# A change to a kernel

A Trainium2 kernel in raw Bass. Each change is traced through the code before it is run; then its result is given, and at the end why.

## The inputs

The reference program's inputs, by name, type and shape:

~~~text
L0_attn_x: float32 [8, 512, 128]
L0_attn_Wq: float32 [128, 128]
L0_attn_bq: float32 [128]
L0_attn_Wk: float32 [128, 128]
L0_attn_bk: float32 [128]
L0_attn_Wv: float32 [128, 128]
L0_attn_bv: float32 [128]
L0_attn_Wo: float32 [128, 128]
L0_attn_bo: float32 [128]
L0_ffn_W1: float32 [8, 128, 512]
L0_ffn_b1: float32 [8, 512]
L0_ffn_W2: float32 [8, 512, 128]
L0_ffn_b2: float32 [8, 128]
L0_ffn_Wr: float32 [128, 8]
L0_ffn_br: float32 [8]
L1_attn_Wq: float32 [128, 128]
L1_attn_Wk: float32 [128, 128]
L1_attn_Wv: float32 [128, 128]
L1_attn_Wo: float32 [128, 128]
L1_ffn_router_w: float32 [16, 128]
L1_ffn_router_b: float32 [16]
L1_ffn_w1: float32 [16, 128, 512]
L1_ffn_b1: float32 [16, 512]
L1_ffn_w2: float32 [16, 512, 128]
L1_ffn_b2: float32 [16, 128]
~~~

## The kernel

This version passes the check below. Parts that the changes do not touch are left out, as marked.

~~~python
from contextlib import ExitStack
import concourse.bass as bass
import numpy as np
from concourse import mybir
ALU = mybir.AluOpType
ACT = mybir.ActivationFunctionType
F32 = mybir.dt.float32
BF16 = mybir.dt.bfloat16
I32 = mybir.dt.int32
U32 = mybir.dt.uint32
AX_X = mybir.AxisListType.X
P = 128
D = 128
BATCHES, SEQ = 8, 512
TOKENS = BATCHES * SEQ
NT = TOKENS // P
GT = SEQ // P
NG = NT // GT
# ... lines 19 to 29 left out
assert CAPACITY == S1 * P and NG * E1 == P
PAIRS = 2 * TOKENS
REGION = TOKENS + S0 * P
PADDING = float(2 ** 20)
SPARE = MOE[0]["tiles"] * S0 * P - PAIRS
ROW = D + 1
WROW = FC * P + FC * D + FC + D
FFN0, ATTN, FFN1, LINATTN = range(4)
SUBLAYERS = [FFN0, ATTN, FFN0, FFN1, LINATTN, FFN1]
# ... lines 39 to 59 left out
BLOCKS = 20
FRONTS = 4
# ... lines 62 to 66 left out
assert SOON <= -(-(KNOWN * GT * P * 2 - E0 * (S0 * P - 1)) // (S0 * P))
def constant_layout():
    at, out = 0, {}
    for name, n in [("ident", P), ("before", P), ("ones", P), ("tokid", NT), ("eoff", E1),
# ... lines 71 to 73 left out
        out[name] = (at, n)
        at += n
    return out, at
def constants():
# ... lines 78 to 86 left out
    put("tokid", np.arange(NT)[None, :] * P + p[:, None])
    put("eoff", np.arange(E1))
    put("region", np.arange(E1) * REGION)
    put("spare", PAIRS + np.arange(BLOCKS)[None, :] * P + p[:, None])
# ... lines 91 to 107 left out
def weight_layout():
    at, out = 0, {}
    for name, n in WEIGHTS:
        out[name] = (at, n)
        at += n
    return out, at
def build(nc, x_in, cst_in, w_in, ex0_in, ex1_in, out):
# ... lines 115 to 118 left out
    with ctx:
        def sb(name, shape, dt=F32):
            return ctx.enter_context(nc.sbuf_tensor(name, shape, dt))
        def sem(name):
            return ctx.enter_context(nc.semaphore(name))
        X = sb("X", [P, NT, D])
        CST = sb("CST", [P, CN])
        WT = sb("WT", [P, WN])
        BST = sb("BST", [P, NT, 6])
        LN = sb("LN", [P, 12, NT])
        MEAN, RSTD = LN[:, 0, :], LN[:, 1, :]
        YC = sb("YC", [P, 2, 2, GT, D])
        GATE = sb("GATE", [P, 2, NT])
# ... lines 132 to 145 left out
        class Carver:
            def __init__(self):
                self.at = 0
            def __call__(self, shape, dt=F32, rows=P):
                n = int(np.prod(shape)) * (2 if dt == BF16 else 4)
                assert n % 4 == 0
                n //= 4
                assert self.at + n <= ARENA, (self.at, n)
                v = arena[0:rows, self.at:self.at + n]
                self.at += n
                if dt != F32:
                    v = v.bitcast(dt)
                names = "abcde"[:len(shape)]
                if len(shape) > 1:
                    v = v.rearrange(f"p ({' '.join(names)}) -> p {' '.join(names)}",
                                    **{k: s for k, s in zip(names[:-1], shape[:-1])})
                return v
        cv = Carver()
        LG = cv([GT, E1])
        TOP = cv([2, GT, 8])
        WHICH = cv([2, GT, 8], U32)
        WF = cv([GT, E1])
        OH = cv([2, GT, E1])
        PL = cv([2, GT, E1])
        MB = cv([2, GT, E1], BF16)
        SUM = cv([NG + 1, E1], BF16)
        SUMF = cv([E1])
        BEST = cv([2, NT])
        PICK = cv([2, NT])
        R1 = cv([20, NT])
        SLOT = cv([2, NT], U32)
        SEG = cv([E0 + NG * E0 + 1])
        SW = cv([5, NG * E0 + 1])
        SC = cv([4])
        ET = cv([1], I32)
        TS = cv([1], I32)
        CNT = cv([E0], I32)
        ET0 = cv([1], I32)
        TS0 = cv([1], I32)
        FULL = cv([E0])
        TAKEN = cv([E0])
        XRB = cv([2, 2, GT, ROW])
        RKB = cv([2, GT * E0])
        shared = cv.at
        XR = cv([2, NT, ROW])
        WE = cv([RING, WROW])
        XP = cv([XRING, MAIN, ROW])
        XPT = cv([PAIR, MAIN * P])
        HT = cv([PAIR, FC, MAIN * P])
        YS = cv([BLOCKS, D])
        ID = cv([BLOCKS], U32)
        KEY = cv([3, E1])
        LOWER = cv([E1, E1])
# ... lines 199 to 204 stand in the diff
        assert cv.at >= behind
        QH = cv([HI_RING, 2, SEQ], BF16)
        KH = cv([HI_RING, 2, SEQ], BF16)
        VA = cv([V_RING * GT, 2, 4, VPAIR])
        MX = cv([2, 4, GT])
        NMB = cv([2, 4 * GT], BF16)
        NMT = cv([8 * GT], BF16)
        OT = cv([SEQ])
        RD = cv([GT, 4, 2])
        AO = cv([GT, D])
        AT = cv([SEQ])
        QF = cv([2, SEQ])
        QT = cv([2, SEQ])
        QR = cv([2, SEQ])
        QP = cv([PARTS, 2, SEQ], BF16)
        cv = Carver()
        cv.at = behind
        LQM = cv([2, SEQ])
        LQE = cv([2, SEQ])
        LQF = cv([2, SEQ])
        LKM = cv([2, GT, D])
        LKE = cv([2, GT, D])
        LKF = cv([2, GT, D])
        LV = cv([2, GT, D + 1])
        BD = cv([2, D + HEADS])
        LRD = cv([2, GT, HEADS])
        LDN = cv([2, GT, HEADS])
        LAO = cv([2, GT, D])
        LAT = cv([2, SEQ])
        FILL = sb("FILL", [P, S1, ROW])
        ones_bf = sb("ones_bf", [P, P], BF16)
        before_bf = sb("before_bf", [P, P], BF16)
        BUFS = [nc.dram_tensor("dispatched0", (E0 * REGION + SPARE, ROW), F32).ap(),
                nc.dram_tensor("dispatched1", (E1 * REGION, ROW), F32).ap(),
                nc.dram_tensor("dispatched2", (E1 * REGION, ROW), F32).ap()]
        YK = nc.dram_tensor("expert_out", (PAIRS + BLOCKS * P, D), F32).ap()
        QKD = nc.dram_tensor("qk_products", (BATCHES, 2, PRODUCTS, P, SEQ), BF16).ap()
        s_rows = [sem(f"rows_in{c}") for c in range(max(XCHUNKS, XRING))]
        s_cst, s_wt = sem("cst_loaded"), sem("weights_loaded")
        s_zero, s_fill0 = sem("zeros_made"), sem("fill_rows_made")
        s_cleared, s_cleared2 = sem("scratch_cleared"), sem("second_scratch_cleared")
        s_dve, s_pool_chain = sem("dve_step"), sem("pool_step")
        s_xs, s_tr, s_xt = sem("xs_ready"), sem("xs_transposed"), sem("xt_ready")
        s_row = sem("rows_copied")
        s_batch = [sem(f"batch_dispatched{u}") for u in range(2)]
        s_stats, s_rk = sem("batch_stats_ready"), sem("ranks_copied")
        s_lg, s_lgc = sem("logits_done"), sem("logits_copied")
        s_gap, s_ex = sem("score_gap_ready"), sem("gap_exp_ready")
        s_id = sem("tile_ids_ready")
        s_sum = sem("choices_summed")
        s_mask, s_rank = sem("chosen_ready"), sem("ranks_done")
        s_counts, s_tiles, s_tails = sem("counts_done"), sem("tiles_ready"), sem("tails_cleared")
        s_sum1, s_counts1, s_late = sem("last_choices_summed"), sem("late_counts_done"), sem("late_tiles_ready")
        s_known, s_soon_counts, s_soon = sem("first_choices_summed"), sem("first_counts_done"), sem("first_tiles_ready")
        s_first = sem("first_rows_dispatched")
        s_slot, s_disp = sem("slots_ready"), sem("rows_dispatched")
        s_we = [sem(f"expert_in{r}") for r in range(RING)]
        s_xpt, s_xpc = sem("tile_transposed"), sem("tile_copied")
        s_h, s_g = sem("hidden_done"), sem("gelu_done")
        s_y, s_yc = sem("y_done"), sem("y_copied")
        s_yo = [sem(f"y_scattered{r}") for r in range(BLOCKS // S0)]
# ... lines 266 to 271 stand in the diff
        s_fn, s_fx, s_ft = sem("route_scale_ready"), sem("route_rows_ready"), sem("route_rows_turned")
        s_fc, s_wr, s_rope_in = sem("route_rows_copied"), sem("router_loaded"), sem("rope_loaded")
        s_st1, s_rs1 = sem("front_stats_ready"), sem("front_rstd_ready")
        s_xs2, s_tr2, s_xt2 = sem("batch_rows_ready"), sem("batch_rows_transposed"), sem("batch_rows_copied")
        s_av0 = sem("av_bank_cleared")
        s_v7, s_d7 = sem("last_variance_ready"), sem("last_deviation_ready")
        s_d0 = sem("first_deviation_ready")
        s_rot0, s_hi0, s_r10 = sem("first_half_roped"), sem("first_hi_half"), sem("first_rest1_half")
        s_mid0, s_lo0 = sem("first_mid_half"), sem("first_lo_half")
        s_va, s_fill = sem("v_copied"), sem("stack_filled")
        s_st = [sem(f"stack_in{r}") for r in range(QK_RING)]
        s_hi_in = [sem(f"upper_stack_in{r}") for r in range(HI_RING)]
        s_nmi = [sem(f"max_rows_in{r}") for r in range(QK_RING)]
        s_e, s_exp = sem("scores_done"), sem("exp_done")
        s_m, s_mr = sem("max_scores_done"), sem("max_done")
        s_nmt = sem("negmax_turned")
        s_av, s_ot = sem("av_done"), sem("av_copied")
        s_tp, s_td = sem("av_transposed"), sem("av_normalised")
        s_ap, s_at, s_op, s_od = sem("ao_transposed"), sem("at_copied"), sem("wo_done"), sem("residual_done")
        s_lq, s_lqe, s_lqf = sem("lin_q_done"), sem("lin_q_exp"), sem("lin_q_ready")
        s_lk, s_lke, s_lkf = sem("lin_kv_done"), sem("lin_k_exp"), sem("lin_k_ready")
        s_lv, s_kv, s_bd = sem("lin_v_ready"), sem("kv_done"), sem("kv_masked")
        s_ln, s_lao, s_la, s_lat = sem("lin_num_done"), sem("lin_out_ready"), sem("lin_out_t"), sem("lin_at_copied")
        s_lo2, s_lres = sem("lin_wo_done"), sem("lin_residual_done")
        s_l1v, s_l1d, s_l1x = sem("lin_variance_ready"), sem("lin_deviation_ready"), sem("lin_rows_ready")
        s_l1t, s_l1c = sem("lin_rows_turned"), sem("lin_rows_copied")
        s_l2v, s_l2d, s_l2x = sem("next_variance_ready"), sem("next_deviation_ready"), sem("next_rows_ready")
        s_l2t, s_l2c = sem("next_rows_turned"), sem("next_rows_copied")
        s_l1m, s_l2m = sem("lin_rows_centred"), sem("next_rows_centred")
        s_root, s_end = sem("last_roots_ready"), sem("last_deviations_ready")
        s_lmin, s_pl = sem("negative_part_ready"), sem("ranks_read")
        block = ctx.enter_context(nc.Block())
        def ffn_of(L):
            return sum(k in (FFN0, FFN1) for k in SUBLAYERS[:L])
        FFNS = [k for k in SUBLAYERS if k in (FFN0, FFN1)]
        def moe_of(f):
            return MOE[0 if FFNS[f] == FFN0 else 1]
        def first_kind(f):
            return sum(k == FFN0 for k in FFNS[:f])
        TILES0 = [sum(moe_of(j)["tiles"] for j in range(f)) for f in range(len(FFNS) + 1)]
        def expert_loads(f, tau):
            return sum(len(range(tau % RING, moe_of(j)["tiles"], RING)) for j in range(f)) + tau // RING + 1
        def row_loads(f, tau):
            before = sum(len(range(tau % XRING, moe_of(j)["tiles"], XRING)) for j in range(f))
# ... lines 316 to 328 left out
        def opens(L):
            return SUBLAYERS[L] == FFN1 and L + 1 < len(SUBLAYERS)
# ... lines 331 to 333 left out
        def sent_for(L):
            n = sum(k in (FFN0, FFN1) and not under_attention(j) for j, k in enumerate(SUBLAYERS[:L + 1]))
            return 16 * 2 * NT * n - 16 * 2 * GT * KNOWN
        def hidden_chunk(S, q):
            return bank(q, 0, S * P)
        def under_attention(L):
            return L > 0 and SUBLAYERS[L - 1] == ATTN
        def prepares(L):
            return SUBLAYERS[L] == FFN0 and L + 1 < len(SUBLAYERS) and SUBLAYERS[L + 1] == ATTN
        def combined_within(L):
            return NG - 2 if prepares(L) or carries(L) else 0
        def carries(L):
            return SUBLAYERS[L] == FFN0 and L + 1 < len(SUBLAYERS) and SUBLAYERS[L + 1] == FFN1
        def hidden_route(L):
            return L > 0
        def buffer_of(L):
            return BUFS[0 if SUBLAYERS[L] == FFN0 else sum(k == FFN1 for k in SUBLAYERS[:L + 1])]
        def tiles_to(b):
            return min(MOE[0]["tiles"], ((b + 1) * GT * P * 2 + E0 * (S0 * P - 1)) // (S0 * P))
        def rows0(L):
            return NG * sum(k in (ATTN, LINATTN) for k in SUBLAYERS[:L])
        def early_tiles(L):
            return SOON if L == 0 else BEGUN if under_attention(L) else 0
        def begin(L):
            return early_tiles(L) if under_attention(L) else 0
        def outputs_of(L, b):
            return max(tiles_to(b), early_tiles(L) + E0 - 1 if early_tiles(L) else 0)
        def start_of(L, b):
            if b >= NG - 2:
                return MOE[0]["tiles"] + 1 + 2 * (b - NG + 2)
            if carries(L):
                return max(tiles_to(b) + 4, early_tiles(L) + E0 + 3 + 2 * b)
            return max(tiles_to(b) + 6, early_tiles(L) + E0 + 4 + 2 * b)
        def place_of(L, b):
            return start_of(L, b) + 5
        def starting(L, c):
            return [b for b in range(NG) if start_of(L, b) == c]
        def early_starting(L, c):
            return [b for b in range(combined_within(L)) if start_of(L, b) == c]
        def placing(L, c):
            return [b for b in range(NG) if place_of(L, b) == c]
        def last_step(L):
            return place_of(L, NG - 1)
        FIRST = start_of(0, 0)
        def load_outputs(eng, L, b):
            f, u = ffn_of(L), b % 2
            src = YK[0:PAIRS, :].rearrange("(k t p) c -> p k t c", k=2, p=P)
            if f * NG + b >= 2:
# ... lines 382 to 387 stand in the diff
        def batch(n):
            return 0 <= n < NG
        class Chain:
            def __init__(self, eng, s):
                self.eng, self.s, self.n = eng, s, 0
            def __call__(self, ins):
                ins.then_inc(self.s, 1)
                self.n += 1
                self.eng.wait_ge(self.s, self.n)
            def many(self, *all_ins):
                for ins in all_ins:
                    ins.then_inc(self.s, 1)
                self.n += len(all_ins)
                self.eng.wait_ge(self.s, self.n)
        @block.sync
        def _(sp):
            xs, n = x_in.rearrange("(t p) d -> p t d", p=P), NT // XCHUNKS
            for c in range(XCHUNKS):
                sp.dma_start(X[:, n * c:n * c + n, :], xs[:, n * c:n * c + n, :]).then_inc(s_rows[c], 16)
                if c == 0:
                    rope = CL["rope_c"][0]
                    sp.dma_start(CST[:, 0:rope], cst_in[:, 0:rope]).then_inc(s_cst, 16)
                    sp.dma_start(WT[:, 0:ROUTER], w_in[:, 0:ROUTER]).then_inc(s_wr, 16)
            sp.dma_start(WT[:, ROUTER:WN], w_in[:, ROUTER:WN]).then_inc(s_wt, 16)
            sp.dma_start(CST[:, rope:CN], cst_in[:, rope:CN]).then_inc(s_rope_in, 16)
            def clear_experts(buf, e, s_done):
                sp.dma_start(buf[e * REGION:e * REGION + CAPACITY, :].rearrange("(p r) c -> p r c", p=P),
                             FILL[:, :, :]).then_inc(s_done, 16)
            sp.wait_ge(s_zero, 1)
            sp.wait_ge(s_fill0, 1)
            for e in range(E1):
                clear_experts(BUFS[1], e, s_cleared)
            for a in range(E0 * REGION, E0 * REGION + SPARE, S0 * P):
                sp.dma_start(BUFS[0][a:a + S0 * P, :].rearrange("(p r) c -> p r c", p=P),
                             FILL[:, 0:S0, :]).then_inc(s_cleared, 16)
            def fetch(L, b):
                load_outputs(sp, L, b)
            def outputs_landed(f, n):
                wait_outputs(sp, f, n)
            def store_queries(b, n):
                sp.dma_start(QKD[b, 0, PARTS * n:PARTS * n + PARTS].rearrange("a r t -> r a t"),
                             QP[:, :, 0, :]).then_inc(s_qd, 16)
            def store_keys(b, n):
                sp.dma_start(QKD[b, 1, PARTS * n:PARTS * n + PARTS].rearrange("a r t -> r a t"),
# ... lines 432 to 455 left out
            def moe(L):
                f = ffn_of(L)
                m, T0 = moe_of(f), TILES0[ffn_of(L)]
                S, tiles, ex = m["S"], m["tiles"], ex_in[SUBLAYERS[L] == FFN1]
# ... lines 460 to 498 left out
                elif soon:
                    for tau in range(RING):
                        expert_in(tau)
                    sp.wait_ge(s_first, 16 * 2 * GT * KNOWN)
                    for tau in range(XRING):
                        rows_in(tau)
                if S == S0:
                    sp.wait_ge(s_tiles, first_kind(f) + 1)
                    for e in range(E0 // 2):
                        end = sp.value_load(CNT[0:1, e:e + 1], min_val=e * REGION, max_val=e * REGION + TOKENS)
                        sp.dma_start(buf[bass.ds(end, S0 * P), :].rearrange("(p r) c -> p r c", p=P),
                                     FILL[:, 0:S0, :]).then_inc(s_tails, 16)
                if not soon:
                    for tau in range(RING):
                        expert_in(tau)
                ahead = soon + under_attention(L)
                for tau in range(RING, ahead):
                    sp.wait_ge(s_yc, T0 + tau - (RING - 1))
                    if not under_attention(L) and tau + XRING - RING < soon:
                        rows_in(tau + XRING - RING)
                    expert_in(tau)
                if S == S0:
                    sp.wait_ge(s_tails, 16 * E0 * (first_kind(f) + 1))
                if under_attention(L):
                    for u in range(2):
                        sp.wait_ge(s_batch[u], 16 * 2 * GT * (NG // 2))
                else:
                    sp.wait_ge(s_disp, sent_for(L))
                if f == 0:
                    sp.wait_ge(s_cleared, CLEARED)
                for tau in range(soon, XRING if not soon else ahead + XRING - RING):
                    rows_in(tau)
                for tau in range(max(ahead, RING), tiles):
                    sp.wait_ge(s_yc, T0 + tau - (RING - 1))
                    rows_in(tau + XRING - RING)
                    expert_in(tau)
                    if prepares(L):
                        first_stacks(tau)
                if prepares(L):
                    sp.wait_ge(s_fill, 2)
                    sp.wait_ge(s_qd, STORES)
                    load_stacks(0)
                if S == S0:
                    for b in (NG - 2, NG - 1):
                        outputs_landed(f, outputs_of(L, b))
                        fetch(L, b)
# ... lines 545 to 551 stand in the diff
            def attention(L):
                def max_rows(G):
                    r = G % QK_RING
                    sp.wait_ge(s_nmt, G + 1)
                    rows = QS[M_ROW:M_ROW + 2, r].rearrange("o h (a t) -> o (h a) t", t=P)
                    for n in range(BLOCKS32):
                        sp.dma_start(rows[:, :, 32 * n:32 * n + 32], NMT[32 * n:32 * n + 32, :]).then_inc(s_nmi[r], 16)
                def store(b):
                    sp.wait_ge(s_lo, b)
                    for n in range(PARTS):
                        store_queries(b, n)
                        store_keys(b, n)
                for G in range(-1, GROUPS):
                    b, g = G // 4, G % 4
                    if HI_RING <= G + 3 < GROUPS:
                        if g == 1:
                            sp.wait_ge(s_qd, STORES * (b + 2))
                        load_stacks(G + 3)
                    if 0 <= G + 1 < GROUPS:
                        max_rows(G + 1)
                    if 0 <= G < E1:
                        clear_experts(BUFS[2], G, s_cleared2)
                    if g == 0 and batch(b + 1):
                        store(b + 1)
            for L, kind in enumerate(SUBLAYERS):
                if kind in (FFN0, FFN1):
                    moe(L)
                elif kind == ATTN:
                    attention(L)
            sp.wait_ge(s_out, 16 * NG)
        @block.gpsimd
        def _(pool):
            nc.gpsimd.memset(FILL[:, :, 0:D], 0.0).then_inc(s_zero, 1)
            chain = Chain(pool, s_pool_chain)
            pool.wait_ge(s_zero, 1)
            pool.memset(FILL[:, :, D:D + 1], PADDING).then_inc(s_fill0, 1)
            pool.wait_ge(s_fill0, 1)
            chain(pool.memset(LN[:, 7, :], -0.5))
            def send(L, t, k):
                first = L == 0 and t < KNOWN * GT
                pool.indirect_dma_start(buffer_of(L), bass.IndirectOffsetOnAxis(ap=SLOT[:, k, t:t + 1], axis=0),
                                        XR[:, k, t, :], None).then_inc(s_first if first else s_disp, 16)
            def moe(L):
# ... lines 595 to 597 left out
                if L == 0:
                    for t in range(NT):
# ... lines 600 to 609 left out
                def scatter(tau):
                    r, at = tau % out_ring(f), tau % out_ring(f) * S
# ... lines 612 to 614 left out
                    for s in range(at, at + size(f, tau)):
                        pool.indirect_dma_start(YK, bass.IndirectOffsetOnAxis(ap=ID[:, s:s + 1], axis=0),
# ... lines 617 to 637 left out
                if carries(L):
                    for n in range(sent, 2 * NT):
                        send_next(n)
            def linear(L):
                f = ffn_of(L + 1)
                def deviation_of(b, s_in, s_out, n):
# ... lines 644 to 649 left out
                    pool.tensor_tensor(a[1], a[9], a[10], ALU.mult).then_inc(s_out, 1)
# ... lines 651 to 658 left out
                for i in range(NG + 2):
                    if batch(i - 2):
                        dispatch(i - 2, 0)
                    if batch(i + 2) and i + 2 >= FRONTS:
                        deviation_of(i + 2, s_l1v, s_l1d, i + 3 - FRONTS)
# ... lines 664 to 717 left out
            def route_rows(L, r):
# ... lines 719 to 724 left out
                for j in range(GT):
                    ins = pool.tensor_scalar(rows[:, 0, j, 0:D], X[:, t0 + j, :], MEAN[:, t0 + j:t0 + j + 1],
# ... lines 727 to 767 left out
            for L, kind in enumerate(SUBLAYERS):
                if kind in (FFN0, FFN1):
                    moe(L)
                elif kind == ATTN:
# ... lines 772 to 775 left out
        def _(act):
# ... lines 777 to 784 left out
            def open_key_part():
                for h in range(2):
                    ins = act.activation(LKM[:, 0, 2 * h:2 * h + 2], FIRST_KV[:, h, :, 0:D], ACT.Relu, scale=-1.0)
                ins.then_inc(s_lmin, 1)
            def front_single(b):
# ... lines 790 to 792 left out
                for j in range(GT):
                    t = b * GT + j
                    ins = act.activation(XS[:, b % 2, j, :], X[:, t, :], ACT.Identity,
                                         bias=LN[:, 8, t:t + 1], scale=RSTD[:, t:t + 1])
                ins.then_inc(s_l1x, 1)
            def scale_rows(b, z):
                act.wait_ge(s_fn, z + b + 1)
                for j in range(GT):
                    t = b * GT + j
                    ins = act.activation(XR[:, 0, t, 0:D], X[:, t, :], ACT.Identity,
                                         bias=LN[:, 8, t:t + 1], scale=RSTD[:, t:t + 1])
# ... lines 804 to 818 left out
            def tile_gelus(f, tau):
                T0, r, S = TILES0[f], tau % RING, size(f, tau)
                func = ACT.Gelu_apprx_tanh if FFNS[f] == FFN0 else ACT.Gelu
# ... lines 822 to 837 left out
            def moe(L):
# ... lines 839 to 852 left out
                def first_rows():
                    act.wait_ge(s_d0, 1)
                    for j in range(GT):
                        ins = act.activation(XS[:, 0, j, :], X[:, j, :], ACT.Identity,
                                             bias=LN[:, 8, j:j + 1], scale=RSTD[:, j:j + 1])
# ... lines 858 to 867 left out
                for c in range(begin(L), last_step(L) + 1 if carries(L) else tiles):
# ... lines 869 to 891 left out
                    for b in range(FRONTS):
                        if SUBLAYERS[L] == FFN1 and front_of(b) == c + 3:
# ... lines 894 to 905 left out
            def attention(L):
# ... lines 907 to 930 left out
                def exp(G, j, k):
# ... lines 932 to 934 left out
                    act.activation(PT[:, G % 2, j, k, :], bank(4 + k % 2),
                                   ACT.Exp, scale=float(1.0 / np.sqrt(HD))).then_inc(s_exp, 1)
# ... lines 937 to 987 left out
            def linear(L):
                f = ffn_of(L + 1)
                def centre(rows, b, s, s_mid, n):
                    act.wait_ge(s, n)
                    for j in range(GT):
                        t = b * GT + j
                        ins = act.activation(rows[:, j, 0:D], X[:, t, :], ACT.Identity, bias=LN[:, 8, t:t + 1])
                    ins.then_inc(s_mid, 1)
                def scale(rows, b, s_mid, s_in, s_out, n):
                    act.wait_ge(s_mid, n)
                    act.wait_ge(s_in, n)
                    for j in range(GT):
                        t = b * GT + j
                        ins = act.activation(rows[:, j, 0:D], rows[:, j, 0:D], ACT.Identity, scale=RSTD[:, t:t + 1])
                    ins.then_inc(s_out, 1)
                def front_centre(b):
                    if b >= FRONTS:
                        act.wait_ge(s_l1t, b - 1)
                        centre(XS[:, b % 2], b, s_l1v, s_l1m, b + 1 - FRONTS)
                def front_scale(b):
                    if b >= FRONTS:
                        scale(XS[:, b % 2], b, s_l1m, s_l1d, s_l1x, b + 1 - FRONTS)
                    elif b >= 2:
# ... lines 1011 to 1017 left out
                def negative_parts(b):
# ... lines 1019 to 1023 left out
                    act.activation(LQM[:, u], bank(1), ACT.Relu, scale=-1.0).then_inc(s_lmin, 1)
# ... lines 1025 to 1028 left out
                    act.activation(LKM[:, u], kv[:, :, 0:D], ACT.Relu, scale=-1.0).then_inc(s_lmin, 1)
                def exps(b):
                    u = b % 2
                    act.wait_ge(s_lmin, 2 * b + 2)
                    act.activation(LQE[:, u], LQM[:, u], ACT.Exp, scale=-1.0).then_inc(s_lqe, 1)
                    act.activation(LKE[:, u], LKM[:, u], ACT.Exp, scale=-1.0).then_inc(s_lke, 1)
# ... lines 1035 to 1043 left out
                def batch_scale(r):
# ... lines 1045 to 1047 left out
                    scale(XR[:, 0, r * GT:r * GT + GT], r, s_l2m, s_l2d, s_l2x, min(r + 1, ROOTS))
# ... lines 1049 to 1051 left out
                        act.wait_ge(s_lg, NG * f + r)
                    act.activation(XT[:, 1, :], bank(0), ACT.Copy).then_inc(s_l2c, 1)
                def second_rows(r):
                    act.wait_ge(s_l2x, r + 1)
                    act.activation(XR[:, 1, r * GT:r * GT + GT, 0:D], XR[:, 0, r * GT:r * GT + GT, 0:D], ACT.Copy)\
                       .then_inc(s_row, 1)
                def first_exps():
                    act.wait_ge(s_lmin, 1)
                    act.activation(LKE[:, 0], LKM[:, 0], ACT.Exp, scale=-1.0).then_inc(s_lke, 1)
                    act.wait_ge(s_lq, 1)
                    act.activation(LQM[:, 0], bank(1), ACT.Relu, scale=-1.0).then_inc(s_lmin, 1)
                    act.wait_ge(s_lmin, 2)
                    act.activation(LQE[:, 0], LQM[:, 0], ACT.Exp, scale=-1.0).then_inc(s_lqe, 1)
                first_exps()
                front_rows(1)
                for i in range(NG + 1):
                    if batch(i - 1):
                        if i - 1 >= ROOTS:
                            last_root(i - 1)
                        batch_centre(i - 1)
                    if batch(i + 1):
                        negative_parts(i + 1)
                    if batch(i - 1):
                        batch_scale(i - 1)
                    if batch(i + 1):
                        exps(i + 1)
                    if batch(i - 1):
                        batch_rows(i - 1)
                    if batch(i + 2):
                        front_centre(i + 2)
                    if batch(i):
                        out_rows(i)
                    if batch(i + 2):
                        front_scale(i + 2)
                    if batch(i - 1):
                        second_rows(i - 1)
                    if batch(i + 2):
                        front_rows(i + 2)
            for L, kind in enumerate(SUBLAYERS):
                if kind in (FFN0, FFN1):
                    moe(L)
                elif kind == ATTN:
                    attention(L)
                else:
# ... lines 1096 to 1101 stand in the diff
        def _(pe):
            pe.wait_ge(s_cst, 16)
            def rank_tokens(out, b, E, n):
                pe.wait_ge(s_mask, n)
                m_ = MB[:, b % 2].rearrange("p a b -> p (a b)")[:, 0:GT * E]
                pe.matmul(out, before_bf[:, :], m_, start=True, stop=False)
                for j in range(GT - 1):
                    pe.matmul(out[:, E * (j + 1):E * GT].rearrange("p (a b) -> p a b", b=E), ones_bf[:, :],
                              m_[:, E * j:E * j + E].unsqueeze(1).to_broadcast((P, GT - 1 - j, E)),
                              start=False, stop=False)
                pe.matmul(out.rearrange("p (a b) -> p a b", b=E), ones_bf[:, :],
                          SUM[:, b, 0:E].unsqueeze(1).to_broadcast((P, GT, E)), start=False, stop=True)\
                  .then_inc(s_rank, 1)
            def count_first(L, out):
                pe.wait_ge(s_known, first_kind(ffn_of(L)) + 1)
                pe.matmul(out.rearrange("p (a b) -> p a b", b=E0), ones_bf[:, :],
                          SUM[:, 1:KNOWN + 1, 0:E0], start=True, stop=True).then_inc(s_soon_counts, 1)
            def route(L):
                E = E0
                wr = wt("r0")
                def turn_rows(b):
                    pe.wait_ge(s_fx, b + 1)
                    if b >= 2:
                        pe.wait_ge(s_fc, b - 1)
                    for j in range(GT):
                        mm = pe.transpose(bank(b % 2, P * j, P * j + P), XR[:, 0, b * GT + j, 0:D], ident)
                    mm.then_inc(s_ft, 1)
                def logits(b):
                    u = b % 2
                    pe.wait_ge(s_fc, b + 1)
                    if b >= 2:
                        pe.wait_ge(s_lgc, b - 1)
                    for j in range(GT):
                        mm = pe.matmul(bank(2 + u, E * j, E * j + E), XT[:, u, P * j:P * j + P], wr,
                                       start=True, stop=True)
                    mm.then_inc(s_lg, 1)
                def ranks(b):
                    rank_tokens(bank(4 + b % 2, 0, GT * E), b, E, b + 1)
                turn_rows(0)
                pe.wait_ge(s_wr, 16)
                logits(0)
                ranks(0)
                turn_rows(1)
# ... lines 1145 to 1286 left out
            def attention(L):
# ... lines 1288 to 1318 left out
                def weigh(G, k):
                    q, o = G // 2, G % 2
                    if k == 0:
# ... lines 1322 to 1324 left out
                        elif o == 0:
# ... lines 1326 to 1560 left out
            for L, kind in enumerate(SUBLAYERS):
                if kind in (FFN0, FFN1):
                    moe(L)
                elif kind == ATTN:
# ... lines 1565 to 1568 left out
        def _(dve):
            chain = Chain(dve, s_dve)
            def group_stats(t0):
                for j in range(GT):
                    ins = dve.bn_stats(BST[:, bass.ds(t0 + j, 1), :].rearrange("p a b -> p (a b)"),
                                       X[:, bass.ds(t0 + j, 1), :].rearrange("p a b -> p (a b)"))
                return ins
            def gather(g, b, k):
                if k == 0:
                    dve.wait_ge(s_yin[b % 2], 32 * (NG // 2 * g + b // 2 + 1))
                for j in range(GT):
                    t = b * GT + j
                    ins = dve.scalar_tensor_tensor(out=X[:, t, :], in0=YC[:, b % 2, k, j, :],
                                                   scalar=GATE[:, k, t:t + 1], in1=X[:, t, :],
                                                   op0=ALU.mult, op1=ALU.add)
                if k == 0:
                    chain(ins)
                else:
                    ins.then_inc(s_comb, 1)
                    dve.wait_ge(s_comb, NG * g + b + 1)
# ... lines 1589 to 1653 left out
            def normalise(L, i, u, *waits):
                for s, n in waits:
                    dve.wait_ge(s, n)
                for j in range(GT):
                    t = i * (2 * GT) + (GT * u + j)
                    ins = dve.tensor_scalar(XS[:, u, j, :], X[:, bass.ds(t, 1), :].rearrange("p a b -> p (a b)"),
# ... lines 1660 to 1745 left out
            def route(L):
# ... lines 1747 to 1757 left out
                dve.tensor_copy(before_bf[:, :], cst("before"))
# ... lines 1759 to 1768 left out
                for b in range(NG):
# ... lines 1770 to 1773 left out
                    elif b == KNOWN - 1:
# ... lines 1775 to 1780 left out
                    elif b + 1 < NG:
# ... lines 1782 to 1819 left out
            def even_gates(f):
                gates = shares(f)
                for k in range(2):
                    chain(dve.tensor_scalar(GATE[:, k, :], gates[k], 0.5, None, ALU.mult))
            def moe(L):
# ... lines 1825 to 1836 left out
                elif E == E1:
# ... lines 1838 to 1846 left out
                    for k in range(2):
                        chain(dve.scalar_tensor_tensor(out=GATE[:, k, :], in0=r[17 + k], scalar=0.5, in1=r[15],
# ... lines 1849 to 1881 left out
                fronts = range(FRONTS if E == E1 else 0)
                tile_in(begin(L))
                tile_in(begin(L) + 1)
                for c in range(begin(L) + 1, last_step(L) + 1 if carries(L) else tiles + 1):
                    if c + 1 < tiles:
                        tile_in(c + 1)
                    for b in fronts:
                        if front_of(b) == c:
                            gather(f, b, 0)
                        if front_of(b) == c - 1 and L + 1 < len(SUBLAYERS):
                            moments(b)
                    if prepares(L):
                        for b in early_starting(L, c):
                            gather(f, b, 0)
                    if carries(L):
# ... lines 1897 to 1899 left out
                        for b in starting(L, c):
                            gather(f, b, 0)
# ... lines 1902 to 1904 left out
                        tile_out(c - 1)
                    if prepares(L):
                        for b in early_starting(L, c):
                            gather(f, b, 1)
                            group_stats(b * GT).then_inc(s_st1, 1)
                        if c == FIRST + 1:
                            dve.wait_ge(s_st1, 1)
                            chain.many(*[dve.bn_aggr(LN[:, 0:10:9, t], BST[:, t, :]) for t in range(GT)])
                            inverse_deviation(0, s_d0)
                        if c == FIRST + 4:
                            rope(0, 0)
                            rope(0, 1)
                        if c == FIRST + 5:
                            rope(0, 2)
                            rope(0, 3)
                            first_add(0)
                        if c == FIRST + 6:
                            values_front(0)
                        if c == FIRST + 7:
                            first_rest(0)
                            first_add(1)
                        if c == FIRST + 9:
                            first_low(0)
                            first_rest(1)
                        if c == FIRST + 11:
                            first_low(1)
                    if E == E1 and c == 3:
                        late_table()
                    for b in fronts:
                        if front_of(b) == c:
                            gather(f, b, 1)
                        if front_of(b) == c - 1 and L + 1 < len(SUBLAYERS):
                            inverse_deviation(b)
                    if carries(L):
                        for b in starting(L, c - 1):
                            inverse_deviation(b)
                        for b in starting(L, c - 4):
                            chosen_out(b, E1, n + b)
                            if b == NG - 1:
                                add_chosen(b, E1, n + b).then_inc(s_sum1, 1)
                            else:
                                chain(add_chosen(b, E1, n + b))
                        for b in starting(L, c):
# ... lines 1948 to 1957 stand in the diff
                    if k == 1:
                        group_stats(b * GT).then_inc(s_st1, 1)
                def norm_front(b):
                    normalise(L, b // 2, b % 2, (s_rs1, b))
                def maxima(G, j, w):
                    n = 2 * j + w
                    head, a = n // GT, n % GT
                    dve.wait_ge(s_m, 8 * G + n + 1)
                    dve.tensor_reduce(MX[:, G % 2, head:4:2, a],
                                      PS[:, 1024 * w:1024 * w + 1024].rearrange("p (a b) -> p a b", a=2),
                                      AX_X, ALU.max).then_inc(s_mr, 1)
                def negmax(G):
                    mx = MX[:, G % 2].rearrange("p a b -> p (a b)")
                    dve.wait_ge(s_mr, 8 * G + 8)
                    chain(dve.tensor_scalar(NMB[:, 0, :], mx, -1.0, None, ALU.mult))
                    chain(dve.scalar_tensor_tensor(out=NMB[:, 1, :], in0=mx, scalar=-1.0, in1=NMB[:, 0, :],
                                                   op0=ALU.mult, op1=ALU.subtract))
                    if G > 0:
                        dve.wait_ge(s_nmi[(G - 1) % QK_RING], 16 * BLOCKS32 * ((G - 1) // QK_RING + 1))
                    dve.transpose(NMT[:, :], NMB.rearrange("p k c -> p (k c)")).then_inc(s_nmt, 1)
                def normalised(q):
                    sums = bank(7).rearrange("p (a j w) -> p a j w", a=GT, j=4)[:, :, :, 0:VCOLS]\
                                  .rearrange("p a j (o r) -> p a j o r", o=2)
                    heads = AO.rearrange("p a (q o j d) -> p a j q o d", q=2, o=2, j=4)[:, :, :, q % 2]
                    dve.wait_ge(s_tp, q + 1)
                    chain(dve.reciprocal(RD[:, :, :, :], sums[:, :, :, :, HD]))
                    if q % 2 == 0 and q >= 2:
                        dve.wait_ge(s_ap, q // 2)
                    for o in range(2):
                        ins = dve.tensor_tensor(heads[:, :, :, o], sums[:, :, :, o, 0:HD],
                                                RD[:, :, :, o].unsqueeze(3).to_broadcast((P, GT, 4, HD)), ALU.mult)
                    ins.then_inc(s_td, 1)
                def residual(b):
                    dve.wait_ge(s_op, b + 1)
                    xb = X[:, b * GT:b * GT + GT, :]
                    dve.tensor_tensor(xb, bank(7).rearrange("p (a b) -> p a b", a=GT), xb, ALU.add)\
                       .then_inc(s_od, 1)
                    dve.wait_ge(s_od, b + 1)
                    chain(dve.tensor_tensor(xb, xb, wt("bo").unsqueeze(1).to_broadcast((P, GT, D)), ALU.add))
                    group_stats(b * GT).then_inc(s_stats, 1)
                def last_rows():
                    b, u = NG - 1, (NG - 1) % 2
                    a = [LN[:, k, b * GT:b * GT + GT] for k in range(12)]
# ... lines 2001 to 2010 left out
                    for j in range(GT):
                        t = b * GT + j
                        ins = dve.tensor_scalar(XRB[:, u, 0, j, 0:D], X[:, t, :], MEAN[:, t:t + 1], RSTD[:, t:t + 1],
# ... lines 2014 to 2084 left out
            def linear(L):
# ... lines 2086 to 2122 left out
                def residual(b):
                    xb = X[:, b * GT:b * GT + GT, :]
                    dve.wait_ge(s_lo2, b + 1)
                    dve.tensor_tensor(xb, bank(7).rearrange("p (a b) -> p a b", a=GT), xb, ALU.add)\
# ... lines 2127 to 2157 left out
                for i in range(NG + 1):
                    if batch(i):
                        by_head(i)
                    if batch(i + 2) and i + 2 >= FRONTS:
                        gather(f - 1, i + 2, 0)
                        gather(f - 1, i + 2, 1)
# ... lines 2164 to 2168 left out
                    if i == 0:
                        moments(FRONTS - 1)
                        inverse_deviation(FRONTS - 1)
# ... lines 2172 to 2179 left out
            for L, kind in enumerate(SUBLAYERS):
                if kind in (FFN0, FFN1):
                    moe(L)
                elif kind == ATTN:
# ... lines 2184 to 2235 left out
~~~

## The check

Each version is built for the chip and then run in the instruction-level simulator with its race detector on. The run must end, and the outputs must be finite and agree with the reference within bounds. A version can fail by a data race, a semaphore race, a deadlock, NaN or inf, wrong values, a read of memory that it has not written, or a refusal by the build. The simulator fills memory that was never written with NaN and refuses most reads of bytes that still belong to an earlier tile.

## Change 1, to the kernel above

~~~diff
--- before.py
+++ after.py
@@ -199,6 +199,10 @@
         behind = cv.at
         cv = Carver()
         cv.at = shared
+        YL = cv([NG - FRONTS, 2, GT, D])
+        assert cv.at <= shared + 2 * NT * ROW
+        cv = Carver()
+        cv.at = shared
         QS = cv([QK_RING, 4, SEQ], BF16)
         KS = cv([QK_RING, 4, SEQ], BF16)
         PT = cv([2, 4, GT, SEQ])
@@ -266,6 +270,8 @@
         s_yin = [sem(f"y_gathered{u}") for u in range(2)]
         s_comb = sem("group_combined")
         s_out = sem("out_stored")
+        s_lasts = [sem(f"last_y_gathered{n}") for n in range(2)]
+        s_weighed = sem("last_y_weighed")
         s_proj, s_rope, s_rot = sem("projected"), sem("rope_read"), sem("qk_roped")
         s_hi, s_r1, s_mid, s_lo = sem("hi_part"), sem("rest1"), sem("mid_part"), sem("lo_part")
         s_qd = sem("qk_parts_stored")
@@ -382,6 +388,13 @@
                 eng.wait_ge(s_comb, f * NG + b - 1)
             for k in range(2):
                 eng.dma_start(YC[:, u, k], src[:, k, b * GT:b * GT + GT, :]).then_inc(s_yin[u], 16)
+        def load_last(eng, b):
+            src = YK[0:PAIRS, :].rearrange("(k t p) c -> p k t c", k=2, p=P)
+            if b < NG - 2:
+                eng.wait_ge(s_comb, (len(FFNS) - 1) * NG + b - 1)
+            landed = s_lasts[b - (NG - 2)] if b >= NG - 2 else s_yin[b % 2]
+            for k in range(2):
+                eng.dma_start(YL[:, b - FRONTS, k], src[:, k, b * GT:b * GT + GT, :]).then_inc(landed, 16)
         def wait_outputs(eng, f, n):
             for r in range(out_ring(f)):
                 eng.wait_ge(s_yo[r], scattered0(f, r) + scattered(f, r, n))
@@ -545,7 +558,10 @@
                 else:
                     for b in range(FRONTS, NG):
                         outputs_landed(f, late_to(b))
-                        fetch(L, b)
+                        if L + 1 < len(SUBLAYERS):
+                            fetch(L, b)
+                        else:
+                            load_last(sp, b)
                 if prepares(L):
                     load_stacks(1)
                     load_stacks(2)
@@ -1096,6 +1112,18 @@
                     linear(L)
             res = out.rearrange("(t p) d -> p t d", p=P)
             for b in range(NG):
+                if b == NG - 1:
+                    act.wait_ge(s_lasts[1], 32)
+                    for k in range(2):
+                        for j in range(GT):
+                            t = b * GT + j
+                            ins = act.activation(YL[:, b - FRONTS, k, j, :], YL[:, b - FRONTS, k, j, :], ACT.Identity,
+                                                 scale=GATE[:, k, t:t + 1])
+                        ins.then_inc(s_weighed, 1)
+                    act.wait_ge(s_comb, NG * (len(FFNS) - 1) + b)
+                    act.dma_start(res[:, b * GT - GT:b * GT, :], X[:, b * GT - GT:b * GT, :]).then_inc(s_out, 16)
+                elif b == NG - 2:
+                    continue
                 act.wait_ge(s_comb, NG * (len(FFNS) - 1) + b + 1)
                 act.dma_start(res[:, b * GT:b * GT + GT, :], X[:, b * GT:b * GT + GT, :]).then_inc(s_out, 16)
         @block.tensor
@@ -1948,10 +1976,30 @@
                             gather(f, b, 1)
                         for b in placing(L, c):
                             place(b, E1, bank(5, 0, GT * E1), n + b)
+                def gather_last(b):
+                    if b == NG - 2:
+                        dve.wait_ge(s_lasts[0], 32)
+                    else:
+                        dve.wait_ge(s_yin[b % 2], 32 * (NG // 2 * f + b // 2 + 1))
+                    for k in range(2):
+                        for j in range(GT):
+                            t = b * GT + j
+                            ins = dve.scalar_tensor_tensor(out=X[:, t, :], in0=YL[:, b - FRONTS, k, j, :],
+                                                           scalar=GATE[:, k, t:t + 1], in1=X[:, t, :],
+                                                           op0=ALU.mult, op1=ALU.add)
+                        if k == 0:
+                            chain(ins)
+                    ins.then_inc(s_comb, 1)
+                def add_weighed(b):
+                    xb = X[:, b * GT:b * GT + GT, :]
+                    dve.wait_ge(s_weighed, 1)
+                    chain(dve.tensor_tensor(xb, YL[:, b - FRONTS, 0], xb, ALU.add))
+                    dve.wait_ge(s_weighed, 2)
+                    dve.tensor_tensor(xb, YL[:, b - FRONTS, 1], xb, ALU.add).then_inc(s_comb, 1)
                 if L == len(SUBLAYERS) - 1:
-                    for b in range(FRONTS, NG):
-                        gather(f, b, 0)
-                        gather(f, b, 1)
+                    for b in range(FRONTS, NG - 1):
+                        gather_last(b)
+                    add_weighed(NG - 1)
             def attention(L):
                 def combine_front(b, k):
                     gather(ffn_of(L - 1), b, k)
~~~

### Trace

1. The hunks in order.
 - Arena: `YL = cv([NG - FRONTS, 2, GT, D])` at `shared`, over the first bytes of `XR`.
 - Semaphores: `s_lasts[0]`, `s_lasts[1]` and `s_weighed`.
 - `load_last`: DMA from `YK` into `YL`, incrementing `s_yin` or `s_lasts`.
 - SP tail of `moe`: the last sublayer uses `load_last` in place of `fetch`.
 - ACT tail: it scales batch 7 of `YL` by `GATE` in place, and moves the store of batch 6 into trip 7.
 - DVE tail: `gather_last` for batches 4 to 6 and `add_weighed(7)`, writing `X` and incrementing `s_comb`.

2. Sizes. NT = 32, GT = 4, NG = 8, FRONTS = 4, ROW = 129. `YL` is 4·2·4·128 = 4096 words. `XR` is 2·32·129 = 8256 words, and one k plane is 4128. So `YL` lies wholly inside plane k = 0 of `XR`, and `assert cv.at <= shared + 2 * NT * ROW` holds. The carver is recreated with `cv.at = shared` afterwards, and `behind` was taken earlier, so no other view moves.

3. Is `XR` still being read when `YL` is filled? Its plane 0 is the source of the row dispatch: `pool.indirect_dma_start(buffer_of(L), ..., XR[:, k, t, :], None)`. For L = 5, `under_attention(5)` is false because sublayer 4 is LINATTN, so SP takes `sp.wait_ge(s_disp, sent_for(L))`. The sublayers counted are 0, 3 and 5, so n = 3 and the value is 16·64·3 less the `KNOWN` share, which goes to `s_first`. That is every such increment up to this sublayer, so a pass of the wait means each send has finished. The Trainium skill's DMA page says only the full increment shows that a DMA has landed, and the full total is what is asked for.
 SP meets this wait before it issues any `rows_in` that follows it, and well before `load_last`.

4. Other readers of plane 0: ACT's `second_rows` copies `XR[:, 0]` to `XR[:, 1]` and increments `s_row`. The sends of k = 1 use that result. PE turns the plane 0 rows before `s_l2t`, and ACT's copy out (`s_l2c`) precedes logits, slots and sends. The pool waits joining these lie in left-out lines. The data flow shows the order, since a slot depends on the logits of its batch. No printed reader or writer of `XR` comes after the last dispatch. Attention's `QS` and its neighbours belong to sublayer 1; the linear sublayer's printed buffers start at `behind`, past `XR`.

5. `load_last` by hand; `len(FFNS)` = 4, so the base is 24.
 - b = 4: SP waits `s_comb` ≥ 27 and adds 32 to `s_yin[0]`.
 - b = 5: it waits 28 and adds 32 to `s_yin[1]`.
 - b = 6 and b = 7: no `s_comb` wait, on `s_lasts[0]` and `s_lasts[1]`, 32 each.
 Could batch 4's increments meet batch 2's wait? 27 means batches 0, 1 and 2 are combined, and DVE increments for batch 2 only after its own wait of 32·(12 + 1 + 1) = 448 on `s_yin[0]`. The same holds for batch 5 with batch 3. Batches 6 and 7 have semaphores of their own, used once, so dropping the `s_comb` wait lets nothing mix. Each batch has its own slot in `YL`, so no slot is reused either.
 `YK` rows are read after `outputs_landed(f, late_to(b))`, unchanged.

6. DVE. `gather_last(4)` waits `s_yin[0]` ≥ 32·(12 + 2 + 1) = 480: three whole FFNs give 384, and batches 0, 2 and 4 give 96. It is exact. Batch 5 matches on `s_yin[1]`, and batch 6 waits `s_lasts[0]` ≥ 32.
 Within a batch the k = 1 pass reads the `X` that k = 0 wrote. The Trainium skill's VectorE page warns that DRAIN does not make a same-engine read after write safe. `if k == 0: chain(ins)` puts a semaphore wait between the passes, on the last of four in-order instructions. After k = 1 there is no wait on `s_comb`, where the old `gather` had one. Does a neighbour need it? The next batch touches other columns of `X` and another slot of `YL`, and `add_weighed(7)` touches batch 7. Nothing on DVE reads the unwaited bytes.

7. `add_weighed(7)`. `YL[:, 3, 0]` and `xb` are both [P, 4, 128] fp32 in SBUF starting at partition 0, so the quadrants agree and the operands are legal. The first add waits `s_weighed` ≥ 1 and is chained; the second waits ≥ 2 and then increments `s_comb` to 32.

8. ACT. Trips 0 to 5 wait 25 to 30 and store as before. Trip 6 hits `continue`. Trip 7 waits `s_lasts[1]` ≥ 32, so both k halves have landed. It then scales `YL` by `GATE[:, k, t:t + 1]`, a [P, 1] scale that the skill's ScalarE page allows as a per-partition pointer.
 Who orders `GATE` for ACT? DVE writes it through `chain` before the gathers, and ACT has already waited `s_comb` ≥ 30 in trip 5; that closes it. The eight activations touch disjoint [P, 128] pieces, one read and one write each, so in-place use has no dependence between instructions. `ins.then_inc(s_weighed, 1)` sits inside the k loop, giving 1 after the four pieces of k = 0 and 2 after k = 1. ACT is strict FIFO, per the same skill.

9. Stores. In trip 7, `s_comb` ≥ 31 means batch 6 is combined, and `X[:, b * GT - GT:b * GT, :]` is columns 24 to 27, which is batch 6. Execution falls out of the `if` to the wait for 32 and the store of 28 to 31. That makes six plus two stores, 128 on `s_out`, equal to SP's `16 * NG`.

10. A cycle? ACT's scaling needs trip 5's `s_comb` of 30 and SP's load of 7. SP needs `s_comb` of at most 28 plus scattered outputs. DVE reaches 31 without ACT's scaling, then waits `s_weighed`. ACT increments it before it waits 31 or 32. The chain is acyclic.

11. Values: batch 7 becomes X + g0·y0 + g1·y1, with each product rounded apart in fp32 before its add, the same sum up to fp32 rounding. Every `YL` byte read is written by its load first. Three more semaphores leave the printed list under the 256 on the core, of which some are reserved.

12. No fault is found. The riskiest access is the load of `YL` over `XR` while sends might still read it, closed by `sp.wait_ge(s_disp, sent_for(L))`. Next is the in-place scaling on ACT, closed by `s_lasts[1]` and `s_weighed`. What remains uncertain is the left-out code that touches `XR` in the last sublayer. The forecast is that the version passes.

Verdict before the run: it passes the check (chance of passing: 90 in 100).

### Result

The version passed the check. It also gave the right result on a Trainium2 chip.

## Why change 1 passed

A near version failed with a semaphore race:

~~~text
SemaphoreRace: SP (I-4018) increments semaphore 165:y_gathered1 from 448 to 464 and is not ordered after DVE (I-22079)'s wait for it >= 448, which can be met by Activation (I-10293) (incremented it to 432), Activation (I-10294) (incremented it to 448) and also by Activation (I-10294) (incremented it to 448) and this update: on hardware the wait may pass after either.
~~~

From that version to this one:

~~~diff
--- before.py
+++ after.py
@@ -391,4 +391,6 @@
         def load_last(eng, b):
             src = YK[0:PAIRS, :].rearrange("(k t p) c -> p k t c", k=2, p=P)
+            if b < NG - 2:
+                eng.wait_ge(s_comb, (len(FFNS) - 1) * NG + b - 1)
             landed = s_lasts[b - (NG - 2)] if b >= NG - 2 else s_yin[b % 2]
             for k in range(2):
~~~

The easiest place to break is the shared `s_yin[b % 2]` in `load_last`. Batches 4 and 5 have their own slots in `YL`, so no reuse of a slot forces them to wait for an earlier batch. Their DMAs still add to semaphores on which DVE waits for batches 2 and 3.

The line that keeps it right is `eng.wait_ge(s_comb, (len(FFNS) - 1) * NG + b - 1)`. For b = 5 it asks for 28. DVE brings `s_comb` to 28 when it combines batch 3, after its wait on `s_yin[1]` for 32·(12 + 1 + 1) = 448. Batch 4 asks for 27 and is ordered in the same way behind batch 2.

The near version lacks just this guard. Its message shows SP's I-4018 raising `y_gathered1` from 448 to 464, likely batch 5's first load. It is unordered with DVE's wait for 448, which Activation's I-10293 and I-10294 were meant to satisfy. The message states the rule: a wait must not be one that different increments can meet. The Trainium skill's DMA page gives the hazard: with two DMAs in flight on one semaphore, the later one's early completions can fill the count before the earlier data has landed.

Batches 6 and 7 need no such wait, since each has its own semaphore in `s_lasts`. In the kernel before the change, `load_outputs` held the matching wait on `s_comb`.

The trace in hindsight. Step 5 decided it: it asked whether batch 4's increments could meet batch 2's wait, and closed that with 27 on `s_comb` and 448 on `s_yin[0]`, saying the same for batch 5 with batch 3. That second pair is likely the one in the near version's message. The recount agrees: 24 + 4 = 28, and 384 + 96 = 480 for batch 4's own wait.

Step 12 ranks the `YL` load over `XR` as riskiest; the near failure instead came at the shared count. Step 4 leaned on left-out waits for the order of `XR`'s readers. The simulator pass leaves no race found there in that run, and the chip run gave the right result.

To carry over. When loads move to buffers of their own but still increment a shared semaphore, check that each new increment is ordered after the earlier wait on that semaphore, or after the increments which that wait counts, even where no memory is reused.
